# A change to a kernel

A Trainium2 kernel in raw Bass. Each change is traced through the code before it is run; then its result is given, and at the end why.

## The inputs

From the reference program:

~~~python
kernel_name = 'mk_cond_resid_d2_seqx_r2_b19722'
_drawn_inputs = setup_inputs
def setup_inputs(seed: int=0):
    np.random.seed(seed)
    _w = jnp.asarray
    def _rec_inputs():
        import jax
        import jax.numpy as jnp
        _rk = jax.random.key(seed)
        x = -0.000125 + 0.9999 * jax.random.normal(jax.random.fold_in(_rk, 1), (8, 512, 2048), jnp.float32)
        _lenS = 512 - jax.random.randint(jax.random.fold_in(_rk, 7), (8,), 0, max(1, 512 // 4) + 1, jnp.int32)
        _lenS2 = 512 - jax.random.randint(jax.random.fold_in(_rk, 8), (8,), 0, max(1, 512 // 4) + 1, jnp.int32)
        itok_B_3_7 = jax.random.randint(jax.random.fold_in(_rk, 11), (8,), 3, 8, jnp.int32)
        itok_B_0_23 = jax.random.randint(jax.random.fold_in(_rk, 12), (8,), 0, 24, jnp.int32)
        return (x, itok_B_3_7, itok_B_0_23)
    x, itok_B_3_7, itok_B_0_23 = _rec_inputs()
    def _L0_cond_setup():
        import jax, jax.numpy as jnp
        import numpy as np
        MAX_LORAS, OUT, IN = (8, 2048, 2048)
        B, S = (4, 1024)
        key = jax.random.key(seed)
        k1, k2, k3 = jax.random.split(key, 3)
        x = jax.random.normal(k1, (B, S, IN), dtype=jnp.float32)
        weight = jax.random.normal(k2, (MAX_LORAS, OUT, IN), dtype=jnp.float32) * 0.02
        adapter_ids = jax.random.randint(k3, (B,), 0, MAX_LORAS, dtype=jnp.int32)
        return {'x': x, 'weight': weight, 'adapter_ids': adapter_ids}
    _L0_cond_all = _L0_cond_setup()
    _L0_cond_in = {k: v for k, v in _L0_cond_all.items() if k in ('weight',)}
    del _L0_cond_all
    def _L1_cond_setup():
        import jax, jax.numpy as jnp
        import numpy as np
        R = 16
        ALPHA = 32
        SCALING = ALPHA / R
        SLOTS = 32
        IN_F = 2048
        OUT_F = 2048
        B, T = (8, 512)
        key = jax.random.key(seed)
        k1, k2, k3, k4, k5, k6 = jax.random.split(key, 6)
        x = jax.random.normal(k1, (B, T, IN_F), dtype=jnp.float32)
        adapter_mapping = jax.random.randint(k2, (B,), 0, SLOTS, dtype=jnp.int32)
        W = jax.random.normal(k3, (OUT_F, IN_F), dtype=jnp.float32) * 0.02
        b = jax.random.normal(k4, (OUT_F,), dtype=jnp.float32) * 0.02
        lora_As = jax.random.normal(k5, (SLOTS, IN_F, R), dtype=jnp.float32) * 0.02
        lora_Bs = jax.random.normal(k6, (SLOTS, R, OUT_F), dtype=jnp.float32) * 0.02
        return {'x': x, 'adapter_mapping': adapter_mapping, 'W': W, 'b': b, 'lora_As': lora_As, 'lora_Bs': lora_Bs}
    _L1_cond_all = _L1_cond_setup()
    _L1_cond_in = {k: v for k, v in _L1_cond_all.items() if k in ('W', 'b', 'lora_As', 'lora_Bs')}
    del _L1_cond_all
    return {'x': x, 'itok_B_3_7': itok_B_3_7, 'itok_B_0_23': itok_B_0_23, 'L0_cond_weight': _L0_cond_in['weight'], 'L1_cond_W': _L1_cond_in['W'], 'L1_cond_b': _L1_cond_in['b'], 'L1_cond_lora_As': _L1_cond_in['lora_As'], 'L1_cond_lora_Bs': _L1_cond_in['lora_Bs']}
def setup_inputs(seed=0):
    import zlib
    import numpy as np
    out = dict(_drawn_inputs(seed))
    spreads = {}
    factors = {'L1_cond_b': 5.385}
    for name, (base, spread) in spreads.items():
        noise = np.random.default_rng([zlib.crc32(name.encode()), seed]).standard_normal(out[name].shape)
        drawn = base * np.exp(spread * noise) if base else spread * noise
        out[name] = jnp.asarray(drawn.astype(out[name].dtype))
    for name, factor in factors.items():
        out[name] = (out[name] * factor).astype(out[name].dtype)
    return out
~~~

## The kernel

This version passes the check below. Parts that the changes do not touch are left out, as marked.

~~~python
from contextlib import ExitStack
import concourse.bass as bass
from concourse import mybir
P = 128
F32 = mybir.dt.float32
F32R = mybir.dt.float32r
I32 = mybir.dt.int32
ALU = mybir.AluOpType
ACT = mybir.ActivationFunctionType
LORA_SCALING = 32.0 / 16.0
A_SUM = [(2, 0, ALU.subtract), (1, 3, ALU.subtract), (0, 3, ALU.add), (2, 3, ALU.add), (0, None, None),
         (0, 1, ALU.add), (3, None, None)]
# ... lines 13 to 15 left out
INTO = [((3, 1),), ((0, 1),), ((0, 1), (3, 1)), ((2, 1), (3, -1)), ((1, 1), (3, 1)), ((0, -1), (1, 1)),
        ((0, -1), (2, -1))]
FIRST = [1, 4, 3, 0]
LAST = [6, 5, 6, 4]
# ... lines 20 to 22 left out
INNER = 7
IN_X = [True, False, True, False, True, True, False]
BEGIN = [True, True, False, False, False, False, True]
INNER_INTO = [0, 3, 1, 1, 3, 2, 0]
INNER_FIRST = [0, 2, 5, 1]
INNER_LAST = [6, 3, 5, 4]
# ... lines 29 to 36 stand in the diff
    SLOTS, _, _, R = lora_a.shape
    HALF = KT // 2
    PARTS = 2
    KP = KT // PARTS
    NG = P // (2 * R)
    TILES = NB * NT
    Q = NT // 4
    OUTER = len(A_SUM)
    PER_GROUP = OUTER * INNER
# ... lines 46 to 59 stand in the diff
    def x1_stores(n):
# ... lines 61 to 66 stand in the diff
        bias_sb = ctx.enter_context(nc.sbuf_tensor("bias_sb", [P, NT], F32))
        ids_sb = ctx.enter_context(nc.sbuf_tensor("ids_sb", [1, 2, NB], I32))
        banks = [ctx.enter_context(nc.psum_tensor(f"bank{i}", [P, TOK], F32)) for i in range(8)]
# ... lines 70 to 78 stand in the diff
            x_hi = sb1("x_hi", [P, KT, TOK], F32R)
            x_lo = sb1("x_lo", [P, KT, TOK], F32R)
            w_hi.append(sb1("w_hi1", [P, KT, P], F32R))
            w_lo = [sb1(f"w_lo{s}", [P, KT, P], F32R) for s in range(2)]
            x1_raw = [sb1(f"x1_raw{s}", [P, TOK]) for s in range(2)]
            x1_hi = [sb1(f"x1_hi{s}", [P, TOK], F32R) for s in range(2)]
            x1_lo = [sb1(f"x1_lo{s}", [P, TOK], F32R) for s in range(2)]
            x1_neg = [sb1(f"x1_neg{s}", [P, TOK]) for s in range(2)]
            h_mix = sb1("h_mix", [P, TOK], F32R)
            a_raw = sb1("a_raw", [P, KT, R])
# ... lines 89 to 95 stand in the diff
            def sb2(name, shape, dt=F32):
# ... lines 97 to 102 stand in the diff
            xq.append(sb2("xq2", [P, Q, TOK]))
            xq.append(xq3)
            c3 = sb2("c3", [P, 4, Q, TOK])
            c0 = sb2("c0", [P, 4, Q, TOK])
            c2 = sb2("c2", [P, 4, Q, TOK])
            c1 = sb2("c1", [P, 4, Q, TOK])
            c_sum = [c0, c1, c2, c3]
        bank_y, bank_x = banks[0:4], banks[4:8]
        ids_loaded = sem("ids_loaded")
        bias_loaded = sem("bias_loaded")
        w_loaded = [[sem(f"w_loaded{s}_{part}") for part in range(PARTS)] for s in range(2)]
# ... lines 114 to 131 left out
        b_ready = sem("b_ready")
        h_part = sem("h_part")
# ... lines 134 to 150 stand in the diff
        xc_hi_done = sem("xc_hi_done")
        xc_ready = sem("xc_ready")
        acc_done = sem("acc_done")
# ... lines 154 to 173 stand in the diff
            sp.dma_start(ids_sb[:, 0, :], ids0).then_inc(ids_loaded, 16)
            sp.dma_start(ids_sb[:, 1, :], ids1).then_inc(ids_loaded, 16)
            for c in range(2):
                sp.dma_start(x_raw[:, c * KX:(c + 1) * KX], xT[0, c]).then_inc(x_first[c], 16)
            sp.dma_start(bias_sb[:], bias).then_inc(bias_loaded, 16)
            sp.wait_ge(ids_loaded, 32)
            for b in range(NB):
                adapter = sp.value_load(ids_sb[0:1, 0, b:b + 1], min_val=0, max_val=ADAPTERS - 1)
                for t in range(NT):
                    n = b * NT + t
                    s = n % 2
                    if n >= 2:
                        sp.wait_ge(w_ready, (n - 1) * PARTS)
                    for part in range(PARTS):
# ... lines 188 to 201 stand in the diff
                pool.dma_start(x_raw[:, c * KX:(c + 1) * KX], xT[b, c]).then_inc(x_loaded[c], 16)
            def load_a(b):
# ... lines 204 to 206 left out
            def load_b(b, half):
                if 2 * b + half > 0:
                    pool.wait_ge(b_ready, 2 * b + half)
                slot = pool.value_load(ids_sb[0:1, 1, b:b + 1], min_val=0, max_val=SLOTS - 1)
                for copy in range(P // R):
# ... lines 212 to 237 stand in the diff
                if B_SUM[o] is None:
                    source = x1s[group * 4 + B_PLAIN[o] % 2 * 2 + right,
                                 B_PLAIN[o] // 2 * HALF + row:B_PLAIN[o] // 2 * HALF + row + Q]
# ... lines 241 to 268 stand in the diff
            load_a(0)
            load_q(0)
            negatives = 0
            for b in range(NB):
                for t in range(NT):
                    n = b * NT + t
                    s = n % 2
                    quad = t // HALF * 2 + b % 4 // 2
                    pool.wait_ge(x1_sum, n + 1)
                    pool.dma_start(x1s[b, t], x1_raw[s][:]).then_inc(x1_stored[s], 16)
                    for i in BEGINS[quad]:
                        pool.dma_start(xss[b // 4, i, b % 2, t % HALF], x1_raw[s][:]).then_inc(x1_stored[s], 16)
                    for i in ADDS[quad]:
                        pool.dma_start(xss[b // 4, i, b % 2, t % HALF], x1_raw[s][:],
                                       accum_op=ALU.add).then_inc(x1_stored[s], 16)
                    for i in SUBTRACTS[quad]:
                        negatives += 1
                        pool.wait_ge(x1_neg_done, negatives)
                        pool.dma_start(xss[b // 4, i, b % 2, t % HALF], x1_neg[s][:],
# ... lines 288 to 314 stand in the diff
                        load_xq(0, 1)
# ... lines 316 to 381 stand in the diff
                s = n % 2
                act.wait_ge(w_loaded[s][part], (n // 2 + 1) * 16)
                ks = slice(part * KP, (part + 1) * KP)
                act.activation(w_hi[s][:, ks], w_raw[s][:, ks], ACT.Copy).then_inc(w_hi_done, 1)
            def x_hi_part(b, c):
# ... lines 387 to 390 left out
                act.activation(x_hi[:, c * KX:(c + 1) * KX, :], x_raw[:, c * KX:(c + 1) * KX, :],
                               ACT.Copy).then_inc(x_hi_done, 1)
            def a_hi(b):
                act.wait_ge(a_loaded, (b + 1) * 16)
                for g in range(NG):
                    act.activation(a_mix[:, :, g, 0:R], a_raw[:], ACT.Copy).then_inc(a_hi_done, 1)
# ... lines 397 to 408 stand in the diff
                act.wait_ge(x1_sum, n + 1)
                if n >= 2:
                    old_b, old_t = divmod(n - 2, NT)
# ... lines 412 to 414 left out
                        act.wait_ge(h_done, old_b + 1)
                act.activation(x1_hi[s][:], x1_raw[s][:], ACT.Copy).then_inc(x1_hi_done, 1)
# ... lines 417 to 438 stand in the diff
            for c in range(XC):
                if c % (XC // 2) == 0:
# ... lines 441 to 445 left out
            for b in range(NB):
                for t in range(NT):
                    n = b * NT + t
                    if t == NT - 1 and b < NB - 1:
# ... lines 450 to 453 left out
                    if n + 2 < TILES:
# ... lines 455 to 457 left out
                    if t == NT - 1 and b < NB - 1:
                        x_hi_part(b + 1, XC - 1)
# ... lines 460 to 484 stand in the diff
                s = n % 2
                ks = slice(part * KP, (part + 1) * KP)
                dve.wait_ge(w_hi_done, n * PARTS + part + 1)
                dve.tensor_tensor(w_lo[s][:, ks], w_raw[s][:, ks], w_hi[s][:, ks].bitcast(F32),
                                  ALU.subtract).then_inc(w_ready, 1)
            def x_lo_part(b, c):
                ks = slice(c * KX, (c + 1) * KX)
                dve.wait_ge(x_hi_done, b * XC + c + 1)
                dve.tensor_tensor(x_lo[:, ks, :], x_raw[:, ks, :], x_hi[:, ks, :].bitcast(F32),
                                  ALU.subtract).then_inc(x_ready, 1)
            def a_lo(b):
                for g in range(NG):
                    dve.wait_ge(a_hi_done, b * NG + g + 1)
                    dve.tensor_tensor(a_mix[:, :, g, R:2 * R], a_raw[:], a_mix[:, :, g, 0:R].bitcast(F32),
                                      ALU.subtract).then_inc(a_ready, 1)
            def h_lo(b):
                dve.wait_ge(h_hi_done, b + 1)
                for g in range(1, NG, 2):
                    rows = slice(g * 2 * R, (g + 1) * 2 * R)
                    dve.tensor_tensor(h_mix[rows, :], h_sum[rows, :], h_mix[rows, :].bitcast(F32),
                                      ALU.subtract).then_inc(h_ready, 1)
            def b_lo(b, half):
                dve.wait_ge(b_hi_done, 2 * b + half + 1)
# ... lines 508 to 548 stand in the diff
                ks = slice(h * (Q // SPLITS), (h + 1) * (Q // SPLITS))
                dve.wait_ge(xc_hi_done, s * SPLITS + h + 1)
                dve.tensor_tensor(xc[s % 2][:, 1, ks], xq[PLACE[s % INNER]][:, ks], xc[s % 2][:, 0, ks].bitcast(F32),
                                  ALU.subtract).then_inc(xc_ready, 1)
# ... lines 553 to 560 left out
            for b in range(NB):
                for t in range(NT):
                    n = b * NT + t
                    s = n % 2
                    if t == NT - 1 and b < NB - 1:
# ... lines 566 to 570 left out
                    dve.tensor_tensor(x1_raw[s][:], sums[s][:], x_raw[:, t, :], ALU.add).then_inc(x1_sum, 1)
                    if n + 2 < TILES:
# ... lines 573 to 575 left out
                    dve.tensor_tensor(x1_lo[s][:], x1_raw[s][:], x1_hi[s][:].bitcast(F32),
                                      ALU.subtract).then_inc(x1_ready, 1)
                    if t == NT - 1 and b < NB - 1:
                        x_lo_part(b + 1, XC - 1)
# ... lines 580 to 591 stand in the diff
            for h in range(SPLITS):
                xc_lo(1, h)
            for s in range(SEQ):
                outer, j = divmod(s, INNER)
# ... lines 596 to 602 stand in the diff
                        dve.wait_ge(acc_free, (s - 1) * Q + m + 1)
                    for quad, sign in INTO[o]:
                        tile = c_sum[quad][:, i, m]
                        if m == 0 and FIRST[quad] == o and INNER_FIRST[i] == j:
                            dve.wait_ge(c_loaded[quad][i], (group + 1) * 16)
                        if sign > 0:
                            op = dve.tensor_tensor(tile, bank[m][:], tile, ALU.add)
# ... lines 610 to 623 stand in the diff
                b, t, s = n // NT, n % NT, n % 2
                pe.wait_ge(x1_ready, n + 1)
                if t == 0:
                    pe.wait_ge(a_ready, (b + 1) * NG)
                    if b > 0:
                        pe.wait_ge(h_ready, b * (NG // 2))
                a_k = a_mix[:, t, :, :].rearrange("p q r -> p (q r)")
# ... lines 631 to 640 stand in the diff
                    s = n % 2
                    if n >= 2:
                        pe.wait_ge(x1_sum, n - 1)
                    for k in range(KT):
# ... lines 645 to 653 left out
                            mm.then_inc(tile_done, 1)
                        elif t == NT - 1 and k % KX == KX - 1:
# ... lines 656 to 670 stand in the diff
                    if s >= BANK_BEFORE[j]:
# ... lines 672 to 680 stand in the diff
                        pe.matmul(bank[m][:], w[:, 0, k, :], x[:, 0, k, :], start=(k == 0 and BEGIN[j]), stop=False,
                                  skip_group_check=not BEGIN[j])
                        pe.matmul(bank[m][:], w[:, 0, k, :], x[:, 1, k, :], start=False, stop=False,
                                  skip_group_check=not BEGIN[j])
                        mm = pe.matmul(bank[m][:], w[:, 1, k, :], x[:, 0, k, :], start=False,
                                       stop=(k == Q - 1), skip_group_check=not BEGIN[j])
# ... lines 687 to 699 stand in the diff
    from concourse.bass_utils import run_bass_kernel_spmd
# ... lines 701 to 703 left out
    arrays = {
# ... lines 705 to 708 left out
        "w1T": c(L1_cond_W.reshape(nt, P, kt, P).transpose(0, 3, 2, 1)),
# ... lines 710 to 716 left out
    yT = nc.dram_tensor("yT", (nb, nt, P, tok), F32, kind="ExternalOutput").ap()
    build(nc, *args, yT)
    r = run_bass_kernel_spmd(nc, [arrays], core_ids=[0])
    return c(r.results[0]["yT"].reshape(nb, d, tok).transpose(0, 2, 1))
~~~

## The check

Each version is built for the chip and then run in the instruction-level simulator with its race detector on. The run must end, and the outputs must be finite and agree with the reference within bounds. A version can fail by a data race, a semaphore race, a deadlock, NaN or inf, wrong values, a read of memory that it has not written, or a refusal by the build. The simulator fills memory that was never written with NaN and refuses most reads of bytes that still belong to an earlier tile.

## Change 1, to the kernel above

~~~diff
--- before.py
+++ after.py
@@ -29,8 +29,9 @@
 PLACE = [0, 0, 0, 3, 1, 0, 2]
 BANK_BEFORE = [2, 2, 2, 2, 2, 1, 3]
 HAS_SUM = [False, True, True, False, True, True, False]
-SPLIT = [0, 6, 5, 1, 4, 2, 3]
-SPLIT_AT = [(0, 1), (2, 3), (4,), (5, 6)]
+LOW_RANK = {(0, 4): 0, (0, 5): 4, (1, 4): 8, (1, 5): 12, (2, 0): 16, (2, 4): 20, (2, 5): 24, (3, 0): 28,
+            (3, 4): 32, (3, 5): 36, (4, 4): 40, (4, 5): 44, (5, 0): 48, (5, 4): 52, (5, 5): 56, (6, 0): 60}
+LOW_RANK_OF = [(3, 0), (1, 0), (1, 1), (3, 1), (0, 0), (2, 0), (2, 1), (0, 1)]
 def build(nc, xT, ids0, ids1, w0T, w1T, bias, lora_a, lora_b, yT):
     NB, XC, _, KX, TOK = xT.shape
     ADAPTERS, NT, _, KT, _ = w0T.shape
@@ -46,14 +47,16 @@
     SEQ = (NB // 4) * PER_GROUP
     UNITS = OUTER * Q
     WL = 5
-    XR = 4
+    BM = 3
     SPLITS = 2
+    LOW = 4 * Q * 4
     def scratch(name, shape):
         return nc.dram_tensor(name, shape, F32, kind="Internal").ap()
     x1s = scratch("x1s", (NB, NT, P, TOK))
     xss = scratch("xss", (NB // 4, 5, 2, HALF, P, TOK))
-    cis = scratch("cis", (NB, NT, P, TOK))
-    w1s = scratch("w1s", (PER_GROUP, Q, P, 2, Q, P))
+    w1s = scratch("w1s", (PER_GROUP, Q, P, Q, P))
+    hs = scratch("hs", (NB, P, TOK))
+    bs = scratch("bs", (NB, 2, P, HALF * P))
     def x1_writes(n):
         quad = n % NT // HALF * 2 + n // NT % 4 // 2
         return 1 + len(BEGINS[quad] + ADDS[quad] + SUBTRACTS[quad])
@@ -61,6 +64,15 @@
         return sum(x1_writes(i) for i in range(n % 2, n + 1, 2))
     def xc_sums(until):
         return sum(HAS_SUM[s % INNER] for s in range(until))
+    def low_rank_tile(s):
+        outer, j = divmod(s, INNER)
+        first = LOW_RANK.get((outer % OUTER, j))
+        return None if first is None else outer // OUTER * LOW + first
+    def low_rank_place(i):
+        group, e = divmod(i, LOW)
+        quad, right = LOW_RANK_OF[e // HALF]
+        row, m = divmod(e % HALF, Q)
+        return group * 4 + quad % 2 * 2 + right, quad // 2 * HALF + e % HALF, quad, row * 2 + right, m
     with ExitStack() as ctx:
         def sem(name):
             return ctx.enter_context(nc.semaphore(name))
@@ -70,9 +82,8 @@
         with ExitStack() as first:
             def sb1(name, shape, dt=F32):
                 return first.enter_context(nc.sbuf_tensor(name, shape, dt))
-            q_raw = [sb1(f"q_raw{i}", [P, 2, HALF, P]) for i in range(2)]
-            q_out = [sb1(f"q_out{i}", [P, 2, Q, P], F32R) for i in range(2)]
-            sb1("q_rest", [P, 1024])
+            q_raw = [sb1(f"q_raw{i}", [P, 2, HALF, P]) for i in range(3)]
+            sb1("q_rest", [P, 1920])
             x_raw = sb1("x_raw", [P, KT, TOK])
             w_raw = [sb1(f"w_raw{s}", [P, KT, P]) for s in range(2)]
             w_hi = [sb1("w_hi0", [P, KT, P], F32R)]
@@ -89,7 +100,6 @@
             a_mix = sb1("a_mix", [P, KT, NG, 2 * R], F32R)
             b_raw = sb1("b_raw", [P, HALF * P])
             b_mix = sb1("b_mix", [P, HALF * P], F32R)
-            xr = [sb1(f"xr{i}", [P, TOK]) for i in range(XR)]
         sums = banks[0:2]
         h_sum = banks[2]
         with ExitStack() as second:
@@ -97,6 +107,8 @@
                 return second.enter_context(nc.sbuf_tensor(name, shape, dt))
             wl = [sb2(f"wl{i}", [P, 2, Q, P], F32R) for i in range(WL)]
             xq = [sb2("xq0", [P, Q, TOK])]
+            hm = sb2("hm", [P, TOK], F32R)
+            bm = [sb2(f"bm{i}", [P, P], F32R) for i in range(BM)]
             xc = [sb2(f"xc{i}", [P, 2, Q, TOK], F32R) for i in range(2)]
             xq.append(sb2("xq1", [P, Q, TOK]))
             xq3 = sb2("xq3", [P, Q, TOK])
@@ -134,17 +146,19 @@
         h_done = sem("h_done")
         h_hi_done = sem("h_hi_done")
         h_ready = sem("h_ready")
-        xr_loaded = [sem(f"xr_loaded{i}") for i in range(XR)]
-        lora_done = sem("lora_done")
-        ci_done = sem("ci_done")
-        ci_stored = [sem(f"ci_stored{i}") for i in range(XR)]
-        q_loaded = [sem(f"q_loaded{i}") for i in range(2)]
+        h_stored = sem("h_stored")
+        b_stored = sem("b_stored")
+        q_loaded = [sem(f"q_loaded{i}") for i in range(3)]
         q_added = sem("q_added")
-        q_hi_done = sem("q_hi_done")
-        q_ready = sem("q_ready")
-        q_stored = [sem(f"q_stored{i}") for i in range(2)]
+        q_stored = sem("q_stored")
         xq_loaded = [sem(f"xq_loaded{i}") for i in range(4)]
         wl_loaded = [sem(f"wl_loaded{i}") for i in range(WL)]
+        wl_hi_done = sem("wl_hi_done")
+        wl_ready = sem("wl_ready")
+        hm_loaded = sem("hm_loaded")
+        bm_loaded = [sem(f"bm_loaded{i}") for i in range(BM)]
+        low_rank_done = sem("low_rank_done")
+        low_rank_added = sem("low_rank_added")
         c_loaded = [[sem(f"c_loaded{q}_{i}") for i in range(4)] for q in range(4)]
         y_stored = [[sem(f"y_stored{q}_{i}") for i in range(4)] for q in range(4)]
         term_done = sem("term_done")
@@ -154,20 +168,15 @@
         acc_free = sem("acc_free")
         def unit_quads(u):
             return [quad for quad in A_SUM[u // Q][:2] if quad is not None]
-        def q_sum_count(u):
-            return sum(len(unit_quads(i)) - 1 + 4 for i in range(u))
-        def q_load_count(u, i):
-            return sum(len(unit_quads(v)) > i for v in range(u + 1))
-        def piece(which):
-            return q_raw[0][:, which // 2, which % 2 * Q:(which % 2 + 1) * Q]
-        q_of = [0, 3, 0, 1, 2, 3, 1]
-        LORA_FROM, LORA_UNTIL = 4, 4 + NT // 2
-        def lora_tiles(b, t):
-            if b == 0 or not LORA_FROM <= t < LORA_UNTIL:
-                return []
-            return [(t - LORA_FROM) * 2 + i for i in range(2)]
-        def late_lora(s):
-            return s // INNER < 2 and s % INNER in (4, 5), s // INNER * HALF + (s % INNER - 4) * Q
+        def q_sum_count(u, step):
+            return sum(len(unit_quads(i)) - 1 + 4 for i in range(u)) + (step > 0) * (len(unit_quads(u)) - 1) + (
+                0, 0, 2, 3, 4)[step]
+        def q_load_count(u, buf):
+            return sum((v + i) % 3 == buf for v in range(u + 1) for i in range(len(unit_quads(v))))
+        def piece(u, which):
+            return q_raw[u % 3][:, which // 2, which % 2 * Q:(which % 2 + 1) * Q]
+        q_store = [[(0, 0), (6, 1), (5, 3)], [(1, 3), (4, 2)], [(2, 0)], [(3, 1)]]
+        Q_STORES = [3, 5, 6, 7]
         block = ctx.enter_context(nc.Block())
         @block.sync
         def _(sp):
@@ -188,14 +197,33 @@
                         ks = slice(part * KP, (part + 1) * KP)
                         sp.dma_start(w_raw[s][:, ks], w0T[bass.ds(adapter, 1), t, :, ks]
                                      .rearrange("a p k o -> (a p) k o")).then_inc(w_loaded[s][part], 16)
-            for i in range(2):
-                sp.wait_ge(q_stored[i], UNITS * INNER // 2 * 16)
+            def load_bm(i):
+                b, o = low_rank_place(i)[0:2]
+                sp.dma_start(bm[i % BM][:].bitcast(F32), bs[b, o // HALF, :, o % HALF * P:(o % HALF + 1) * P]
+                             ).then_inc(bm_loaded[i % BM], 16)
+            def load_hm(i):
+                sp.dma_start(hm[:].bitcast(F32), hs[low_rank_place(i)[0]]).then_inc(hm_loaded, 16)
+            sp.wait_ge(q_stored, UNITS * INNER * 16)
             for s in range(SEQ):
                 for m in range(Q):
                     n = s * Q + m
                     if n >= WL:
                         sp.wait_ge(acc_done, n - WL + 1)
-                    sp.dma_start(wl[n % WL][:].bitcast(F32), w1s[s % PER_GROUP, m]).then_inc(wl_loaded[n % WL], 16)
+                    sp.dma_start(wl[n % WL][:, 1].bitcast(F32), w1s[s % PER_GROUP, m]).then_inc(wl_loaded[n % WL], 16)
+                    if n == WL:
+                        sp.wait_ge(b_stored, NB * 2 * 16)
+                        for i in range(BM):
+                            load_bm(i)
+                        load_hm(0)
+                    old = low_rank_tile((n - WL) // Q) if n >= WL else None
+                    if old is not None:
+                        i = old + (n - WL) % Q
+                        sp.wait_ge(low_rank_done, i + 1)
+                        if i + BM < 2 * LOW:
+                            load_bm(i + BM)
+                        if (i + 1) % NT == 0 and i + 1 < 2 * LOW:
+                            sp.wait_ge(h_stored, NB * 16)
+                            load_hm(i + 1)
         @block.gpsimd
         def _(pool):
             def load_x(b, c):
@@ -212,26 +240,25 @@
                     pool.dma_start(b_raw[copy * R:(copy + 1) * R, :],
                                    lora_b[bass.ds(slot, 1), :, half * HALF * P:(half + 1) * HALF * P]
                                    .rearrange("s r n -> (s r) n")).then_inc(b_loaded, 16)
+            def store_b(b, half):
+                pool.wait_ge(b_ready, 2 * b + half + 1)
+                pool.dma_start(bs[b, half], b_mix[:].bitcast(F32)).then_inc(b_stored, 16)
+            def store_h(b):
+                pool.wait_ge(h_ready, (b + 1) * (NG // 2))
+                pool.dma_start(hs[b], h_mix[:].bitcast(F32)).then_inc(h_stored, 16)
             def load_q(u):
                 for i, quad in enumerate(unit_quads(u)):
+                    buf = (u + i) % 3
                     for row in range(2):
                         tile = quad // 2 * HALF + row * Q + u % Q
                         ks = slice(quad % 2 * HALF, quad % 2 * HALF + HALF)
-                        pool.dma_start(q_raw[i][:, row], w1T[tile, :, ks]).then_inc(q_loaded[i], 16)
-            def store_q(c):
-                u, i = divmod(c, INNER)
-                pool.wait_ge(q_ready, c + 1)
-                pool.dma_start(w1s[u // Q * INNER + SPLIT[i], u % Q], q_out[c % 2][:].bitcast(F32)
-                               ).then_inc(q_stored[c % 2], 16)
-            def load_xr(b, o):
-                i = b * NT + o
-                if i >= XR:
-                    pool.wait_ge(ci_stored[i % XR], i // XR * 16)
-                pool.dma_start(xr[i % XR][:], x1s[b, o]).then_inc(xr_loaded[i % XR], 16)
-            def store_ci(b, o):
-                i = b * NT + o
-                pool.wait_ge(ci_done, i + 1)
-                pool.dma_start(cis[b, o], xr[i % XR][:]).then_inc(ci_stored[i % XR], 16)
+                        pool.dma_start(q_raw[buf][:, row], w1T[tile, :, ks]).then_inc(q_loaded[buf], 16)
+            def store_q(u, step):
+                if step == 0:
+                    pool.wait_ge(q_loaded[u % 3], q_load_count(u, u % 3) * 2 * 16)
+                pool.wait_ge(q_added, q_sum_count(u, step + 1))
+                for j, which in q_store[step]:
+                    pool.dma_start(w1s[u // Q * INNER + j, u % Q], piece(u, which)).then_inc(q_stored, 16)
             def load_xq(outer, q):
                 group, o = divmod(outer, OUTER)
                 row, right = q // 2 * Q, q % 2
@@ -241,28 +268,34 @@
                 else:
                     source = xss[group, B_SUM[o], right, row:row + Q]
                 pool.dma_start(xq[q][:], source.rearrange("t p n -> p t n")).then_inc(xq_loaded[q], 16)
-            def add_terms(s):
-                if s >= SEQ or not HAS_SUM[s % INNER]:
-                    return
-                j, loads = s % INNER, (s // INNER + 1) * 16
-                into = xq[PLACE[j]][:]
-                if j == 1:
-                    pool.wait_ge(xq_loaded[1], loads)
-                    pool.wait_ge(xc_ready, s * SPLITS)
-                    pool.tensor_tensor(into, xq[1][:], into, ALU.subtract).then_inc(term_done, 1)
-                if j in (2, 4):
-                    pool.wait_ge(xq_loaded[3], loads)
-                    pool.wait_ge(xc_ready, s * SPLITS)
-                    pool.tensor_tensor(into, xq[3][:], into, ALU.subtract).then_inc(term_done, 1)
-                if j == 5:
-                    pool.wait_ge(xq_loaded[2], loads)
-                    pool.tensor_tensor(into, xq[2][:], into, ALU.subtract).then_inc(term_done, 1)
             def place_of(group, quad, i):
                 return group * 4 + quad % 2 * 2 + i % 2, quad // 2 * HALF + i // 2 * Q
             def load_c(group, quad, i):
                 b, t = place_of(group, quad, i)
-                pool.dma_start(c_sum[quad][:, i], cis[b, t:t + Q].rearrange("t p n -> p t n")
+                pool.dma_start(c_sum[quad][:, i], x1s[b, t:t + Q].rearrange("t p n -> p t n")
                                ).then_inc(c_loaded[quad][i], 16)
+            def wl_lo(n):
+                pool.wait_ge(wl_hi_done, n + 1)
+                w = wl[n % WL]
+                pool.tensor_tensor(w[:, 1], w[:, 1].bitcast(F32), w[:, 0].bitcast(F32), ALU.subtract
+                                   ).then_inc(wl_ready, 1)
+            def add_terms(s, h):
+                if s >= SEQ or not HAS_SUM[s % INNER]:
+                    return
+                j, loads = s % INNER, (s // INNER + 1) * 16
+                ks = slice(h * (Q // SPLITS), (h + 1) * (Q // SPLITS))
+                into = xq[PLACE[j]][:, ks]
+                if j == 1:
+                    pool.wait_ge(xq_loaded[1], loads)
+                    pool.wait_ge(xc_ready, (s - 1) * SPLITS + h + 1)
+                    pool.tensor_tensor(into, xq[1][:, ks], into, ALU.subtract).then_inc(term_done, 1)
+                if j in (2, 4):
+                    pool.wait_ge(xq_loaded[3], loads)
+                    pool.wait_ge(xc_ready, (s - 1) * SPLITS + h + 1)
+                    pool.tensor_tensor(into, xq[3][:, ks], into, ALU.subtract).then_inc(term_done, 1)
+                if j == 5:
+                    pool.wait_ge(xq_loaded[2], loads)
+                    pool.tensor_tensor(into, xq[2][:, ks], into, ALU.subtract).then_inc(term_done, 1)
             for c in range(2, XC):
                 pool.dma_start(x_raw[:, c * KX:(c + 1) * KX], xT[0, c]).then_inc(x_first[c], 16)
             pool.wait_ge(ids_loaded, 32)
@@ -288,27 +321,23 @@
                                        accum_op=ALU.add).then_inc(x1_stored[s], 16)
                     if b < NB - 1 and t % KX == KX - 1:
                         load_x(b + 1, t // KX)
-                    if b > 0 and t in (0, 4):
-                        load_b(b - 1, t // 4)
+                    if t in (0, 6):
+                        load_b(b, t // 6)
+                    if t in (4, 10):
+                        store_b(b, t // 10)
                     if t == 3 and b < NB - 1:
                         pool.wait_ge(a_ready, (b + 1) * NG)
                         load_a(b + 1)
-                    if b > 0 and t == LORA_FROM - 1:
-                        for o in range(2):
-                            load_xr(b - 1, o)
-                    for o in lora_tiles(b, t):
-                        if o + 2 < NT:
-                            load_xr(b - 1, o + 2)
-                    for o in lora_tiles(b, t):
-                        store_ci(b - 1, o)
+                    if t == 1 and b > 0:
+                        store_h(b - 1)
                     if n < UNITS * 4:
-                        for i in SPLIT_AT[n % 4]:
-                            store_q(n // 4 * INNER + i)
-                        if n % 4 == 3 and n // 4 + 1 < UNITS:
-                            load_q(n // 4 + 1)
+                        u, step = divmod(n, 4)
+                        store_q(u, step)
+                        if step == 1 and u + 1 < UNITS:
+                            pool.wait_ge(q_stored, u * INNER * 16)
+                            load_q(u + 1)
                     if n == TILES - 11:
-                        for i in range(2):
-                            pool.wait_ge(q_stored[i], UNITS * INNER // 2 * 16)
+                        pool.wait_ge(q_stored, UNITS * INNER * 16)
                         load_xq(0, 0)
                     if n == TILES - 2:
                         pool.wait_ge(w_ready, TILES * PARTS)
@@ -316,66 +345,64 @@
                         load_xq(0, 3)
                         pool.wait_ge(tile_done, TILES - 1)
                         load_xq(0, 2)
+                        for i in range(3):
+                            wl_lo(i)
             pool.wait_ge(tile_done, TILES)
             for i in (0, 3, 1, 2):
                 load_c(0, 3, i)
-            add_terms(1)
-            for i in (0, 3, 1, 2):
-                load_c(0, 0, i)
-            load_b(NB - 1, 0)
-            for o in range(XR):
-                load_xr(NB - 1, o)
-            for s in range(SEQ):
+            for h in range(SPLITS):
+                add_terms(1, h)
+            for n in range(3, SEQ * Q + 13):
+                if n < SEQ * Q:
+                    wl_lo(n)
+                s, step = divmod(n - 4, Q)
                 outer, j = divmod(s, INNER)
-                group, o = divmod(outer, OUTER)
-                if outer + 1 < SEQ // INNER and j in (3, 4, 5):
-                    pool.wait_ge(xc_ready, (s + 2) * SPLITS)
-                    for q in ((1, 3), (0,), (2,))[j - 3]:
-                        load_xq(outer + 1, q)
-                add_terms(s + 2)
-                if s == 4:
-                    load_b(NB - 1, 1)
-                late, first_tile = late_lora(s)
-                if late:
-                    for m in range(Q):
-                        store_ci(NB - 1, first_tile + m)
-                    for m in range(Q):
-                        if first_tile + m + XR < NT:
-                            load_xr(NB - 1, first_tile + m + XR)
-                if s == 2 * INNER:
-                    for i in range(XR):
-                        pool.wait_ge(ci_stored[i], TILES // XR * 16)
+                if step == 1:
+                    add_terms(s + 2, 0)
+                if step == 3 and s >= 0:
+                    add_terms(s + 2, 1)
+                    if outer < SEQ // INNER - 1 and j in (3, 4, 5):
+                        pool.wait_ge(xc_ready, (s + 2) * SPLITS)
+                        for q in ((1, 3), (0,), (2,))[j - 3]:
+                            load_xq(outer + 1, q)
+                if n == 5:
+                    for i in (0, 3, 1, 2):
+                        load_c(0, 0, i)
+                if n == 8:
+                    store_h(NB - 1)
+                    pool.wait_ge(h_stored, NB * 16)
+                    pool.wait_ge(b_stored, NB * 2 * 16)
                     for i in range(2):
                         pool.wait_ge(x1_stored[i], x1_stores(TILES - 2 + i) * 16)
-                    for quad in (2, 1):
-                        for i in (0, 3, 1, 2):
-                            load_c(0, quad, i)
-                for quad, _ in INTO[o]:
-                    i = INNER_INTO[j]
-                    if LAST[quad] == o and INNER_LAST[i] == j:
-                        b, t = place_of(group, quad, i)
-                        if group == 0:
-                            pool.wait_ge(acc_free, (s + 1) * Q)
-                            pool.dma_start(yT[b, t:t + Q].rearrange("t p n -> p t n"), c_sum[quad][:, i]
-                                           ).then_inc(y_stored[quad][i], 16)
-                if group == 1:
-                    for m in range(Q):
+                if n in (9, 13):
+                    for i in (0, 2, 1, 3):
+                        load_c(0, (1, 2)[n // 13], i)
+                if step == 1 and s >= 1:
+                    for done, load in ((s - 1, False), (s - 3, True)):
+                        if not 0 <= done < SEQ:
+                            continue
+                        done_outer, done_j = divmod(done, INNER)
+                        group, o = divmod(done_outer, OUTER)
+                        i = INNER_INTO[done_j]
                         for quad, _ in INTO[o]:
-                            i = INNER_INTO[j]
-                            if LAST[quad] == o and INNER_LAST[i] == j:
+                            if LAST[quad] == o and INNER_LAST[i] == done_j:
                                 b, t = place_of(group, quad, i)
-                                pool.wait_ge(acc_free, s * Q + m + 1)
-                                pool.dma_start(yT[b, t + m], c_sum[quad][:, i, m]).then_inc(y_stored[quad][i], 16)
-                if 2 <= s < PER_GROUP + 2:
-                    old_o, old_j = divmod(s - 2, INNER)
-                    for quad, _ in INTO[old_o]:
-                        i = INNER_INTO[old_j]
-                        if LAST[quad] == old_o and INNER_LAST[i] == old_j:
-                            pool.wait_ge(y_stored[quad][i], 16)
-                            load_c(1, quad, i)
+                                if load and group == 0:
+                                    pool.wait_ge(y_stored[quad][i], 16)
+                                    load_c(1, quad, i)
+                                if not load and done < SEQ - 1:
+                                    pool.wait_ge(acc_free, (done + 1) * Q)
+                                    pool.dma_start(yT[b, t:t + Q].rearrange("t p n -> p t n"), c_sum[quad][:, i]
+                                                   ).then_inc(y_stored[quad][i], 16)
+                                if not load and done == SEQ - 1:
+                                    for m in range(Q):
+                                        pool.wait_ge(acc_free, done * Q + m + 1)
+                                        pool.dma_start(yT[b, t + m], c_sum[quad][:, i, m]
+                                                       ).then_inc(y_stored[quad][i], 16)
             for quad in range(4):
                 for i in range(4):
-                    pool.wait_ge(y_stored[quad][i], (1 + Q) * 16)
+                    last = LAST[quad] == OUTER - 1 and INNER_LAST[i] == INNER - 1
+                    pool.wait_ge(y_stored[quad][i], (1 + (Q if last else 1)) * 16)
         @block.scalar
         def _(act):
             def w_hi_part(n, part):
@@ -397,12 +424,12 @@
             def h_hi(b):
                 act.wait_ge(h_done, b + 1)
                 if b > 0:
-                    act.wait_ge(lora_done, b * NT)
+                    act.wait_ge(h_stored, b * 16)
                 act.activation(h_mix[:], h_sum[:], ACT.Copy).then_inc(h_hi_done, 1)
             def b_hi(b, half):
                 act.wait_ge(b_loaded, (2 * b + half + 1) * 16 * (P // R))
                 if b + half > 0:
-                    act.wait_ge(lora_done, b * NT + half * HALF)
+                    act.wait_ge(b_stored, (2 * b + half) * 16)
                 act.activation(b_mix[:], b_raw[:], ACT.Copy, scale=LORA_SCALING).then_inc(b_hi_done, 1)
             def x1_hi_part(n):
                 s = n % 2
@@ -417,22 +444,18 @@
                 if n % NT >= HALF:
                     act.wait_ge(x1_stored[s], x1_stores(n - 2) * 16)
                     act.activation(x1_neg[s][:], x1_raw[s][:], ACT.Copy, scale=-1.0).then_inc(x1_neg_done, 1)
-            def q_hi(c):
-                u, i = divmod(c, INNER)
-                act.wait_ge(q_loaded[0], q_load_count(u, 0) * 2 * 16)
-                added = q_sum_count(u) + len(unit_quads(u)) - 1 + (0, 0, 0, 1, 2, 3, 4)[i]
-                if added > 0:
-                    act.wait_ge(q_added, added)
-                if c >= 2:
-                    act.wait_ge(q_stored[c % 2], c // 2 * 16)
-                act.activation(q_out[c % 2][:, 0], piece(q_of[SPLIT[i]]), ACT.Copy).then_inc(q_hi_done, 1)
+            def wl_hi(n):
+                act.wait_ge(wl_loaded[n % WL], (n // WL + 1) * 16)
+                if n >= WL:
+                    act.wait_ge(acc_done, n - WL + 1)
+                act.activation(wl[n % WL][:, 0], wl[n % WL][:, 1].bitcast(F32), ACT.Copy).then_inc(wl_hi_done, 1)
             def xc_hi(s, h):
                 ks = slice(h * (Q // SPLITS), (h + 1) * (Q // SPLITS))
                 place = PLACE[s % INNER]
                 if s >= 2:
                     act.wait_ge(acc_done, (s - 1) * Q)
                 if HAS_SUM[s % INNER]:
-                    act.wait_ge(term_done, xc_sums(s + 1))
+                    act.wait_ge(term_done, xc_sums(s) * SPLITS + h + 1)
                 else:
                     act.wait_ge(xq_loaded[place], (s // INNER + 1) * 16)
                 act.activation(xc[s % 2][:, 0, ks], xq[place][:, ks], ACT.Copy).then_inc(xc_hi_done, 1)
@@ -460,25 +483,24 @@
                     if t == 0 and b > 0:
                         h_hi(b - 1)
                         a_hi(b)
-                    if b > 0 and t in (2, 7):
-                        b_hi(b - 1, t // 7)
-                    if n < UNITS * 4:
-                        for i in SPLIT_AT[n % 4]:
-                            q_hi(n // 4 * INNER + i)
+                    if t in (2, 8):
+                        b_hi(b, t // 8)
                     if n == TILES - 4:
                         act.wait_ge(x1_sum, TILES - HALF)
                         for h in range(SPLITS):
                             xc_hi(0, h)
+                    if n == TILES - 2:
+                        for i in range(3):
+                            wl_hi(i)
             act.wait_ge(x1_sum, TILES)
-            for s in range(1, SEQ):
-                for h in range(SPLITS):
-                    xc_hi(s, h)
-                if s == 1:
+            xc_hi(1, 0)
+            for n in range(3, SEQ * Q):
+                s, m = divmod(n, Q)
+                wl_hi(n)
+                if m >= 2 and s + 1 < SEQ:
+                    xc_hi(s + 1, m - 2)
+                if n == 4:
                     h_hi(NB - 1)
-                if s == 2:
-                    b_hi(NB - 1, 0)
-                if s == INNER + 2:
-                    b_hi(NB - 1, 1)
         @block.vector
         def _(dve):
             def w_lo_part(n, part):
@@ -508,41 +530,34 @@
                 dve.scalar_tensor_tensor(out=b_mix[P // 2:P, :], in0=b_raw[P // 2:P, :], scalar=LORA_SCALING,
                                          in1=b_mix[P // 2:P, :].bitcast(F32), op0=ALU.mult,
                                          op1=ALU.subtract).then_inc(b_ready, 1)
-            def add_lora(b, o, bank):
-                i = b * NT + o
-                dve.wait_ge(lora_done, i + 1)
-                dve.wait_ge(xr_loaded[i % XR], (i // XR + 1) * 16)
-                dve.scalar_tensor_tensor(out=xr[i % XR][:], in0=bank[:], scalar=bias_sb[:, o:o + 1],
-                                         in1=xr[i % XR][:], op0=ALU.add, op1=ALU.add).then_inc(ci_done, 1)
-            def q_lo(c):
-                i = c % INNER
-                dve.wait_ge(q_hi_done, c + 1)
-                dve.tensor_tensor(q_out[c % 2][:, 1], piece(q_of[SPLIT[i]]), q_out[c % 2][:, 0].bitcast(F32),
-                                  ALU.subtract).then_inc(q_ready, 1)
-            def split_q(n):
-                u, step = divmod(n, 4)
-                c = u * INNER
+            def add_low_rank(i, bank):
+                b, o, quad, inner, m = low_rank_place(i)
+                dve.wait_ge(low_rank_done, i + 1)
+                dve.wait_ge(c_loaded[quad][inner], (i // LOW + 1) * 16)
+                tile = c_sum[quad][:, inner, m]
+                dve.scalar_tensor_tensor(out=tile, in0=bank[:], scalar=bias_sb[:, o:o + 1], in1=tile, op0=ALU.add,
+                                         op1=ALU.add).then_inc(low_rank_added, 1)
+            def sum_q(u, step):
+                a = [piece(u, which) for which in range(4)]
                 if step == 0:
-                    dve.wait_ge(q_loaded[0], q_load_count(u, 0) * 2 * 16)
+                    dve.wait_ge(q_loaded[u % 3], q_load_count(u, u % 3) * 2 * 16)
                     if len(unit_quads(u)) > 1:
-                        dve.wait_ge(q_loaded[1], q_load_count(u, 1) * 2 * 16)
-                        dve.tensor_tensor(q_raw[0][:], q_raw[0][:], q_raw[1][:], A_SUM[u // Q][2]).then_inc(q_added, 1)
-                    q_lo(c)
-                    q_lo(c + 1)
+                        other = (u + 1) % 3
+                        dve.wait_ge(q_loaded[other], q_load_count(u, other) * 2 * 16)
+                        dve.tensor_tensor(q_raw[u % 3][:], q_raw[u % 3][:], q_raw[other][:], A_SUM[u // Q][2]
+                                          ).then_inc(q_added, 1)
                 if step == 1:
-                    q_lo(c + 2)
-                    dve.wait_ge(q_ready, c + 3)
-                    dve.tensor_tensor(piece(3), piece(3), piece(2), ALU.add).then_inc(q_added, 1)
-                    q_lo(c + 3)
+                    dve.wait_ge(q_added, q_sum_count(u, 1))
+                    dve.wait_ge(q_stored, (u * INNER + Q_STORES[0]) * 16)
+                    dve.tensor_tensor(a[3], a[3], a[2], ALU.add).then_inc(q_added, 1)
+                    dve.wait_ge(q_added, q_sum_count(u, 1) + 1)
+                    dve.tensor_tensor(a[2], a[0], a[2], ALU.subtract).then_inc(q_added, 1)
                 if step == 2:
-                    dve.tensor_tensor(piece(2), piece(0), piece(2), ALU.subtract).then_inc(q_added, 1)
-                    q_lo(c + 4)
-                    dve.tensor_tensor(piece(0), piece(3), piece(0), ALU.subtract).then_inc(q_added, 1)
+                    dve.wait_ge(q_added, q_sum_count(u, 2))
+                    dve.tensor_tensor(a[0], a[3], a[0], ALU.subtract).then_inc(q_added, 1)
                 if step == 3:
-                    q_lo(c + 5)
-                    dve.wait_ge(q_added, q_sum_count(u) + len(unit_quads(u)) - 1 + 3)
-                    dve.tensor_tensor(piece(1), piece(1), piece(0), ALU.subtract).then_inc(q_added, 1)
-                    q_lo(c + 6)
+                    dve.wait_ge(q_added, q_sum_count(u, 3))
+                    dve.tensor_tensor(a[1], a[1], a[0], ALU.subtract).then_inc(q_added, 1)
             def xc_lo(s, h):
                 if s >= SEQ:
                     return
@@ -580,12 +595,10 @@
                     if t == 0 and b > 0:
                         h_lo(b - 1)
                         a_lo(b)
-                    if b > 0 and t in (2, 7):
-                        b_lo(b - 1, t // 7)
-                    for i, o in enumerate(lora_tiles(b, t)):
-                        add_lora(b - 1, o, banks[3 + i])
+                    if t in (2, 8):
+                        b_lo(b, t // 8)
                     if n < UNITS * 4:
-                        split_q(n)
+                        sum_q(n // 4, n % 4)
                     if n == TILES - 4:
                         for h in range(SPLITS):
                             xc_lo(0, h)
@@ -596,7 +609,7 @@
                 group, o = divmod(outer, OUTER)
                 i = INNER_INTO[j]
                 bank = bank_x if IN_X[j] else bank_y
-                late, first_tile = late_lora(s)
+                first_low = low_rank_tile(s)
                 for m in range(Q):
                     dve.wait_ge(acc_done, s * Q + m + 1)
                     if s > 0:
@@ -610,14 +623,12 @@
                         else:
                             op = dve.tensor_tensor(tile, tile, bank[m][:], ALU.subtract)
                     op.then_inc(acc_free, 1)
-                    if late:
-                        add_lora(NB - 1, first_tile + m, bank_y[m])
+                    if first_low is not None:
+                        add_low_rank(first_low + m, bank_y[m])
                     if s == 0 and m == 1:
                         h_lo(NB - 1)
                     if s > 0 and m in (1, 2):
                         xc_lo(s + 1, m - 1)
-                    if m == Q - 1 and s in (1, INNER + 1):
-                        b_lo(NB - 1, s // INNER)
         @block.tensor
         def _(pe):
             def add_h(n):
@@ -631,10 +642,6 @@
                 pe.matmul(h_sum[:], a_k, x1_hi[s][:], start=(t == 0), stop=False)
                 mm = pe.matmul(h_sum[:], a_k, x1_lo[s][:], start=False, stop=(t == NT - 1))
                 mm.then_inc(h_done if t == NT - 1 else h_part, 1)
-            def low_rank(b, o, bank):
-                pe.wait_ge(b_ready, 2 * b + o // HALF + 1)
-                pe.matmul(bank[:], b_mix[:, o % HALF * P:(o % HALF + 1) * P], h_mix[:], start=True,
-                          stop=True).then_inc(lora_done, 1)
             for b in range(NB):
                 for t in range(NT):
                     n = b * NT + t
@@ -656,15 +663,10 @@
                             mm.then_inc(x_free, 1)
                     if n > 0:
                         add_h(n - 1)
-                    for i, o in enumerate(lora_tiles(b, t)):
-                        if (b - 1) * NT + o >= 2:
-                            pe.wait_ge(ci_done, (b - 1) * NT + o - 1)
-                        low_rank(b - 1, o, banks[3 + i])
-            pe.wait_ge(ci_done, (NB - 1) * NT)
             for s in range(SEQ):
                 outer, j = divmod(s, INNER)
                 bank = bank_x if IN_X[j] else bank_y
-                late, first_tile = late_lora(s)
+                first_low, before = low_rank_tile(s), low_rank_tile(s - 1)
                 for m in range(Q):
                     n = s * Q + m
                     w, x = wl[n % WL], xc[s % 2]
@@ -672,9 +674,9 @@
                         pe.wait_ge(acc_free, (s - BANK_BEFORE[j]) * Q + m + 1)
                     if s == 1 and m == 0:
                         pe.wait_ge(h_ready, NB * (NG // 2))
-                    if j == 6 and outer < 2:
-                        pe.wait_ge(ci_done, (NB - 1) * NT + outer * HALF + Q + m + 1)
-                    pe.wait_ge(wl_loaded[n % WL], (n // WL + 1) * 16)
+                    if j in (1, 6) and before is not None:
+                        pe.wait_ge(low_rank_added, before + m + 1)
+                    pe.wait_ge(wl_ready, n + 1)
                     for k in range(Q):
                         if m == 0 and k % (Q // SPLITS) == 0:
                             pe.wait_ge(xc_ready, s * SPLITS + k // (Q // SPLITS) + 1)
@@ -687,13 +689,16 @@
                     mm.then_inc(acc_done, 1)
                     if n == 0:
                         add_h(TILES - 1)
-                    if late:
-                        if j == 4:
-                            pe.wait_ge(h_ready, NB * (NG // 2))
+                    if first_low is not None:
+                        i = first_low + m
+                        if j == 5:
+                            pe.wait_ge(low_rank_added, before + m + 1)
+                        elif s > 0:
                             pe.wait_ge(acc_free, (s - 1) * Q + m + 1)
-                        else:
-                            pe.wait_ge(ci_done, (NB - 1) * NT + first_tile - Q + m + 1)
-                        low_rank(NB - 1, first_tile + m, bank_y[m])
+                        pe.wait_ge(hm_loaded, (i // NT + 1) * 16)
+                        pe.wait_ge(bm_loaded[i % BM], (i // BM + 1) * 16)
+                        pe.matmul(bank_y[m][:], bm[i % BM][:], hm[:], start=True, stop=True
+                                  ).then_inc(low_rank_done, 1)
 def kernel(x, itok_B_3_7, itok_B_0_23, L0_cond_weight, L1_cond_W, L1_cond_b, L1_cond_lora_As, L1_cond_lora_Bs):
     import numpy as np
     import concourse.bacc as bacc
~~~

### Trace

1. Hunks in order.
 - Tables: `SPLIT` goes; `LOW_RANK` and `LOW_RANK_OF` arrive.
 - Scratch: `cis` goes, `w1s` holds one raw copy, `hs` and `bs` are new.
 - SBUF: three `q_raw`, no `q_out` or `xr`; new `hm` and `bm[3]`.
 - Semaphores: `h_stored`, `b_stored`, single `q_stored`, `wl_hi_done`, `wl_ready`, `hm_loaded`, `bm_loaded`, `low_rank_done`, `low_rank_added`.
 - sp: loads `wl[:, 1]`, `bm`, `hm`.
 - Pool: `store_b`, `store_h`, `store_q(u, step)`, `load_c` from `x1s`, `wl_lo`, half-wise `add_terms`, reordered y stores.
 - Scalar: `wl_hi`, new waits in `h_hi` and `b_hi`.
 - Vector: `sum_q`, `add_low_rank`.
 - PE: low-rank matmuls on `bank_y` in the second phase.

2. Sizes: NB=8, NT=KT=16, Q=4, HALF=8, UNITS=28, SEQ=98, LOW=64. The old first set is 28672+32768+16384+8192+65536+32768+27648+8192=220160 B. The new one is 215552 B. The new second set is 32256+32768+24576+131072=220672 B, against 217088 before. With bias and ids (128 B) the peak goes from 220288 to 220800 B. The Trainium skill gives about 208 KiB usable after the scratch, which the passing version already exceeds, so the scratch must be set otherwise. Lines 701 to 703 are left out. 512 B more is not shown to break a limit.

3. Overlay: `wl` is bytes 0 to 20479, `xq0` up to 28671, `hm` up to 30719, `bm` up to 32255. `q_raw` ends at 24575 and the rest is unused `q_rest`. `xc` therefore still starts at `x_raw`. Both sp and pool wait `q_stored` for `UNITS * INNER * 16` before filling this space.

4. Can `pool.wait_ge(q_stored, u * INNER * 16)` be met by newer stores? At u=1, 12 stores are issued and the value is 112. But step 1 stores wait for `q_added`, whose adds follow `dve.wait_ge(q_stored, (u * INNER + Q_STORES[0]) * 16)`, here 160, when exactly ten stores exist. All ten have landed, so the later wait adds nothing and cannot be ambiguous.

5. `load_q(u+1)` writes buffers (u+1)%3 and (u+2)%3. The first was read by the step 0 sum, covered by `q_sum_count(u, 1)`. The second held unit u-1, whose stores are covered by step 4. Pieces stored are 0,1,3, then 3,2, then 0, then 1, the old `q_of` mapping. Piece 0 and piece 1 are overwritten only after their step 0 stores.

6. b path: `load_b` at t=0 and 6, scalar and vector at t=2 and 8, stores at t=4 and 10. `act.wait_ge(b_stored, (2 * b + half) * 16)` equals the stores issued so far. h path: store of b-1 at t=1, next `h_hi` in the following block waits `b * 16`. Both exact.

7. Does `load_hm(0)` read `hs[2]` before a wait on `h_stored`? sp has waited `acc_done` 1. PE waited `h_ready` 14 at b=7, which follows `h_hi(6)`, which waited `h_stored` 96: stores 0 to 5 are complete. Later loads wait 128.

8. Weights: `wl_hi(n)` waits its load, `wl_lo(n)` waits `wl_hi_done`, PE waits `wl_ready` n+1, and sp reloads slot n%5 after `acc_done` n-4. For each sum tile T after tile 1, pool makes the halves at n=4T-3 and 4T-1 and scalar uses them at 4T-2 and 4T-1 after the same `wl_hi`. No cycle appears.

9. `c_sum` overlay: quads 3 and 0 cover `x_hi` and `x_lo`, freed by `tile_done` TILES. Quad 1 covers `h_mix`, `b_mix` and `a_mix`, loaded at n=9 after `h_stored`, `b_stored` and `x1_stored`. `x1s` for b up to 3 was complete through the `x1_raw` reuse waits.

10. PSUM: low-rank at j=4 waits `acc_free` of j=3, the last `bank_y` reader; at j=5 it waits `low_rank_added` of j=4; j=6 and j=1 wait for the preceding adds. `bm` and `hm` are refilled after `low_rank_done`. These hold.

11. Which `c_sum` tile does each low-rank add touch, against the accumulation just before it on VectorE? At (0,4): i=0, quad 3, inner 0; `INNER_INTO[4]` is 3. Different tile. At (0,5): i=4+m, `LOW_RANK_OF[0]` is (3,0), row 1, so quad 3, inner 2. `INTO[0]` is quad 3 and `INNER_INTO[5]` is 2. The same tile `c3[:, 2, m]` is written by `op = dve.tensor_tensor(tile, bank[m][:], tile, ALU.add)` and immediately read and rewritten by `scalar_tensor_tensor`.

12. Is that pair ordered? `op.then_inc(acc_free, 1)` brings `acc_free` to 20+m+1, and nothing before the add waits for it. The waits are `low_rank_done` 5+m and `c_loaded[3][2]`. The matmul behind `low_rank_done` waits `low_rank_added` m+1, `hm_loaded` and `bm_loaded[i % 3]`. The `bm` load for i=4 follows `low_rank_done` 2. None leads back to `acc_free` of s=5. VectorE's queue is FIFO, but the Trainium skill's Vector page says the drain does not make a same-engine read-after-write safe and that stale columns were measured. The printed loop itself waits `acc_free` `(s - 1) * Q + m + 1` on its own engine for such reuse.

13. Among the remaining pairs: (1,5) is quad 1 against quad 0; (2,5) quad 3 inner 1 against inner 2; (3,0) quad 3 inner 3 against inner 0; (5,5) quad 0 inner 1 against inner 2; (6,0) inner 3 against inner 0. All differ. The next access after (3,0), at j=1, is covered by PE's `low_rank_added` wait ahead of `acc_done`. Only outer 0, j=5 collides, and again at outer 7.

14. Forecast: no deadlock, ambiguous wait or wrong index was found. The unordered read-after-write on `c3[:, 2, m]` at s=5 lacks a wait on every schedule, so a race report there is the most likely first failure. The residual doubts are whether the detector counts a same-engine VectorE pair, and the extra 512 B.

Verdict before the run: it fails with a data race (chance of passing: 36 in 100).

### Result

The version failed with a data race.

~~~text
RaceCondition: Single-core race (core 0)
READ(c3) without proper synchronization with prior op WRITE(c3) which is DVE instruction #809, but this READ is only synchronized with DVE instructions through #806.
Prior Instruction I-10636 : DVE TensorTensor wait:S[c_loaded3_2]>=16 out=[dt.float32@c3_set+4096:[[8192, 128], [1, 512]]] in=[dt.float32@bank4_set:[[512, 128], [1, 512]], dt.float32@c3_set+4096:[[8192, 128], [1, 512]]] op=AluOpType.add  update:S[acc_free]++1
Current Instruction I-10639 : DVE TensorScalarPtr wait:S[c_loaded3_2]>=16 out=[dt.float32@c3_set+4096:[[8192, 128], [1, 512]]] in=[dt.float32@bank0_set:[[512, 128], [1, 512]], dt.float32@bias_sb_set+12:[[16, 128], [1, 1]], dt.float32@c3_set+4096:[[8192, 128], [1, 512]]] op0=AluOpType.add reverse0=False op1=AluOpType.add reverse1=False apply_transpose=False is_tensor_scalar_addr=False is_scalar_tensor_tensor=True is_tensor_tensor_scan=False negate_second_output=False  update:S[low_rank_added]++1
~~~

## Trying a fix

Steps 11 and 12 found it: #809 is the add into `c3[:, 2, 3]` at s=5 (offset 4096, `bank4`), I-10639 the `add_low_rank` reading it, covered only through #806. A wait on `acc_free` for this step's own add must precede it; step 13 finds no other colliding pair.

~~~diff
--- before.py
+++ after.py
@@ -625,4 +625,5 @@
                     op.then_inc(acc_free, 1)
                     if first_low is not None:
+                        dve.wait_ge(acc_free, s * Q + m + 1)
                         add_low_rank(first_low + m, bank_y[m])
                     if s == 0 and m == 1:
~~~

Each (s, m) raises `acc_free` once, on the last accumulation just issued, so `s * Q + m + 1` is reached exactly when that write is complete, in both groups. The increment precedes the wait on VectorE's own queue, so no deadlock arises, and no space or count changes. What remains is a second fault hidden behind the first, in the later reloads of `c_sum`, the result stores or the rounding; the recount shows none. Chance of passing: 82 in 100.

The patched version passed the check.

The run confirms that the wait on this step's own `acc_free` removes the report and that no second fault shows; the patched version was not run on a chip. It cures the pair. One number of the cause is false: "`c3[:, 2, 3]`" should be `c3[:, 2, 0]`, since `bank4` is `bank_x[0]`. The wait also stands before adds to other tiles, 120 of 128, which do not read what the step's own accumulation wrote and do not need it.

## Why change 1 failed

The rule is that a VectorE instruction may read what an earlier VectorE instruction wrote only behind a wait that leads back to that write or an explicit drain; queue order alone does not count. It is the detector's. The Trainium skill's VectorE page also holds that the drain alone does not make such a read safe, though in its measured cases one instruction between the two was enough as well; here none stands between them. Before the change the low-rank term went into `xr`, a buffer apart from `c_sum`.

That page's measured stale cases are a `[P,1]` scalar and a tail read first. Here both instructions walk the same 512 columns in the same order, so whether a chip would return stale data is unclear.

The trace in hindsight. Steps 11 and 12 decided it, and step 13's table of tiles held when recounted. Recounted too were the byte totals 220160, 215552 and 220672, the store waits 112 and 160, and the `h_stored` wait 96. Step 2 rested on left-out lines for the space limit. The results settle both doubts of step 14: the detector does count a same-engine VectorE pair, and the extra 512 B did not stop the build. That the patched version passes with one added wait also agrees with the checks closed in steps 4 to 10.

To carry over. When a change adds a second read-modify-write on VectorE beside an existing one, compute both tile indices for every table entry. Where they coincide, look for a wait that covers the first instruction's own increment.
